# A change to a kernel

A Trainium2 kernel in raw Bass. Each change is traced through the code before it is run; then its result is given, and at the end why.

## The inputs

From the reference program:

~~~python
kernel_name = 'mk_macaron_d1_jaxref_r8_63a2c7'
_drawn_inputs = setup_inputs
def setup_inputs(seed: int=0):
    np.random.seed(seed)
    _w = jnp.asarray
    def _L0_attn_setup():
        import jax, jax.numpy as jnp
        import numpy as np
        HEADS = 16
        DIM_HEAD = 64
        key = jax.random.key(seed)
        ks = jax.random.split(key, 5)
        b, n, dim = (4, 256, 128)
        return {'x': jax.random.normal(ks[0], (b, n, dim), dtype=jnp.float32), 'Wq': jax.random.normal(ks[1], (dim, HEADS * DIM_HEAD), dtype=jnp.float32) * dim ** (-0.5), 'Wkv': jax.random.normal(ks[2], (dim, DIM_HEAD), dtype=jnp.float32) * dim ** (-0.5), 'null_kv': jax.random.normal(ks[3], (DIM_HEAD,), dtype=jnp.float32), 'Wout': jax.random.normal(ks[4], (HEADS * DIM_HEAD, dim), dtype=jnp.float32) * (HEADS * DIM_HEAD) ** (-0.5)}
    _L0_attn_in = _L0_attn_setup()
    def _L0_ffn_setup():
        import jax, jax.numpy as jnp
        import numpy as np
        N_HEADS = 16
        NUM_EXPERTS = 4
        TOP_K = 2
        D_MODEL = 128
        GATE_HID = 128
        key = jax.random.key(seed)
        ks = jax.random.split(key, 12)
        B, T, C, E = (2, 128, D_MODEL, NUM_EXPERTS)
        s = 1.0 / np.sqrt(C)
        return {'hidden_states': jax.random.normal(ks[0], (B, T, C), jnp.float32), 'Wq': jax.random.normal(ks[1], (E, C, C), jnp.float32) * s, 'bq': jnp.zeros((E, C), jnp.float32), 'Wk': jax.random.normal(ks[2], (E, C, C), jnp.float32) * s, 'bk': jnp.zeros((E, C), jnp.float32), 'Wv': jax.random.normal(ks[3], (E, C, C), jnp.float32) * s, 'bv': jnp.zeros((E, C), jnp.float32), 'Wg1': jax.random.normal(ks[4], (C, GATE_HID), jnp.float32) * s, 'bg1': jnp.zeros((GATE_HID,), jnp.float32), 'Wg2': jax.random.normal(ks[5], (GATE_HID, E), jnp.float32) / np.sqrt(GATE_HID), 'bg2': jnp.zeros((E,), jnp.float32), 'Wo': jax.random.normal(ks[6], (C, C), jnp.float32) * s, 'bo': jnp.zeros((C,), jnp.float32)}
    _L0_ffn_in = _L0_ffn_setup()
    _d = {'L0_attn_x': _L0_attn_in['x'], 'L0_attn_Wq': _L0_attn_in['Wq'], 'L0_attn_Wkv': _L0_attn_in['Wkv'], 'L0_attn_null_kv': _L0_attn_in['null_kv'], 'L0_attn_Wout': _L0_attn_in['Wout'], 'L0_ffn_Wq': _L0_ffn_in['Wq'], 'L0_ffn_bq': _L0_ffn_in['bq'], 'L0_ffn_Wk': _L0_ffn_in['Wk'], 'L0_ffn_bk': _L0_ffn_in['bk'], 'L0_ffn_Wv': _L0_ffn_in['Wv'], 'L0_ffn_bv': _L0_ffn_in['bv'], 'L0_ffn_Wg1': _L0_ffn_in['Wg1'], 'L0_ffn_bg1': _L0_ffn_in['bg1'], 'L0_ffn_Wg2': _L0_ffn_in['Wg2'], 'L0_ffn_bg2': _L0_ffn_in['bg2'], 'L0_ffn_Wo': _L0_ffn_in['Wo'], 'L0_ffn_bo': _L0_ffn_in['bo']}
    _x0 = _d['L0_attn_x']
    _d['L0_attn_x'] = jax.random.normal(jax.random.fold_in(jax.random.key(seed), 1), (2, 1024, 128), dtype=_x0.dtype)
    del _x0
    return _d
def setup_inputs(seed=0):
    import zlib
    import numpy as np
    out = dict(_drawn_inputs(seed))
    spreads = {'L0_ffn_bq': (0.0, 0.8),
     'L0_ffn_bk': (0.0, 2.0),
     'L0_ffn_bv': (0.0, 0.1),
     'L0_ffn_bg1': (0.0, 2.0),
     'L0_ffn_bg2': (0.0, 0.8),
     'L0_ffn_bo': (0.0, 0.1)}
    factors = {'L0_ffn_Wg1': 8.0}
    for name, (base, spread) in spreads.items():
        noise = np.random.default_rng([zlib.crc32(name.encode()), seed]).standard_normal(out[name].shape)
        drawn = base * np.exp(spread * noise) if base else spread * noise
        out[name] = jnp.asarray(drawn.astype(out[name].dtype))
    for name, factor in factors.items():
        out[name] = (out[name] * factor).astype(out[name].dtype)
    return out
~~~

## The kernel

This version passes the check below. Parts that the changes do not touch are left out, as marked.

~~~python
from contextlib import ExitStack
import concourse.bass as bass
from concourse import mybir
F32 = mybir.dt.float32
BF16 = mybir.dt.bfloat16
ALU = mybir.AluOpType
ACT = mybir.ActivationFunctionType
AX = mybir.AxisListType.X
P = 128
C = 128
EPS = 1e-5
def build(nc, x_in, a_wq, a_wkv, a_null, a_wout, f_wq, f_bq, f_wk, f_bk, f_wv, f_bv,
          f_wg1, f_bg1, f_wg2, f_bg2, f_wo, f_bo, out):
    B, T, _ = x_in.shape
    NT = T // P
    HALF = 512
    E = f_wq.shape[0]
    FH = 16
    FD = C // FH
# ... lines 20 to 26 stand in the diff
    KEYS = T + 1
    RING = 8
    A_LAG = 4
    MASKED = -1e30
    with ExitStack() as ctx:
        def sb(name, shape, dt=F32):
# ... lines 33 to 41 stand in the diff
        stats = sb("stats", [P, B * NT, 6])
# ... lines 43 to 56 left out
        wo_last = sb("wo_last", [P, C])
# ... lines 58 to 62 left out
        g_eq = sb("g_eq", [P, E, E])
# ... lines 64 to 71 stand in the diff
        null_sel = sb("null_sel", [P, PAIRS * AH])
# ... lines 73 to 84 left out
        def carve(shape, dt=F32):
            n = 1
            for k in shape:
                n *= k
            words = n if dt == F32 else (n + 1) // 2
            flat = arena[:, at[0]:at[0] + words]
            at[0] += words
            assert at[0] <= ARENA, at[0]
            if dt != F32:
                flat = flat.bitcast(dt)[:, 0:n]
            if len(shape) == 1:
                return flat
            names = "abcdef"[:len(shape)]
            return flat.rearrange(f"p ({' '.join(names)}) -> p {' '.join(names)}", **dict(zip(names, shape)))
# ... lines 99 to 110 left out
        kvf = carve([KEYS + 1])
        kvr = carve([KEYS + 1])
        at[0] = 0
# ... lines 114 to 121 stand in the diff
        o_unit = carve([2, HALF])
        o_last = carve([4, T // 4])
        num_last = carve([T // 4])
        den_last = carve([T // 4])
        ytmp = carve([4, C])
# ... lines 127 to 133 stand in the diff
        EXP_BANK = [0, 1, 2] * 5 + [1]
        MAX_BANK = [3, 5]
        PV_BANK = 7
        S_BANK = [3, 0]
# ... lines 138 to 141 left out
        wo_loaded = sem("wo_loaded")
# ... lines 143 to 175 left out
        const_ready = sem("const_ready")
# ... lines 177 to 196 left out
        part3_ready = sem("part3_ready")
# ... lines 198 to 217 stand in the diff
        den_ready = sem("den_ready")
# ... lines 219 to 223 left out
        STEPS = [(qh, hh, 4 * qh + k) for qh in range(2) for hh in range(2) for k in range(4)]
        NS = len(STEPS)
# ... lines 226 to 232 left out
        def q_uses(pg, first, h):
# ... lines 234 to 240 stand in the diff
        def _(sp):
            for b in range(B):
                sp.dma_start(x[:, b * NT:(b + 1) * NT, :], x_in[b].rearrange("(t p) c -> p t c", p=P)).then_inc(x_loaded[b], 16)
            for k, w in enumerate((f_wq, f_wk, f_wv)):
                sp.dma_start(w_experts[:, :, k, :], w.rearrange("e c d -> c e d")).then_inc(w_loaded, 16)
            sp.dma_start(w_experts[:, :, 3, :], f_bv.unsqueeze(0).broadcast_to([P, E, C])).then_inc(w_loaded, 16)
# ... lines 247 to 251 left out
            sp.dma_start(bg1[:, :], f_bg1.unsqueeze(1)).then_inc(w_loaded, 16)
# ... lines 253 to 331 stand in the diff
                    sp.wait_ge(proj_done, 2 * pg - 2)
                sp.dma_start(wq_pair[:, par, :], a_wq[:, bass.ds(pl * 2 * AD, 2 * AD)]).then_inc(wq_loaded[par], 16)
            def build_q_s(par, pg):
# ... lines 335 to 337 left out
                for hh in range(2):
                    rows = slice(hh * AD, (hh + 1) * AD)
# ... lines 340 to 342 left out
            def attention():
# ... lines 344 to 346 left out
                def body(b, pl, last):
                    for k in range(2):
                        pg = b * PAIRS + pl + k
                        if not (last and k == 1):
                            build_q_s((k + 1) % 2, pg + 1)
                        if not last:
                            nxt = pl + k + 2
                            load_wq(k, pg + 2, nxt % PAIRS if isinstance(nxt, int) else nxt)
# ... lines 355 to 369 left out
        def _(pool):
            nc.gpsimd.memset(ident[:, :], 1.0).then_inc(const_ready, 1)
            nc.gpsimd.memset(tri[:, :, :], 1.0).then_inc(const_ready, 1)
            pool.wait_ge(const_ready, 2)
            nc.gpsimd.affine_select(out=ident[:, :], in_=ident[:, :], compare_op=ALU.is_equal, fill=0.0, base=0,
# ... lines 375 to 381 stand in the diff
                pool.sem_inc(pool_waited, 1)
            nc.gpsimd.memset(causal[:, :], 0.0).then_inc(const_ready, 1)
            nc.gpsimd.tensor_copy(ident_bf[:, :], ident[:, :]).then_inc(const_ready, 1)
            nc.gpsimd.memset(null_sel[:, :], 0.0).then_inc(const_ready, 1)
            pool.wait_ge(const_ready, 8)
            nc.gpsimd.affine_select(out=causal[:, :], in_=causal[:, :], compare_op=ALU.is_ge, fill=MASKED, base=0,
                                    pattern=[[-1, P]], channel_multiplier=1).then_inc(const_ready, 1)
            pool.wait_ge(const_ready, 9)
            def split(f):
                for c in range(4):
                    k, s = c // 2, slice((c % 2) * HALF, (c % 2 + 1) * HALF)
                    pool.wait_ge(part1_ready, 4 * f + c + 1)
                    nc.gpsimd.tensor_tensor(qkr[:, k, s], qkf[:, k, s], parts[:, k, 0, s], ALU.subtract).then_inc(rest_ready, 1)
                for c in range(4):
                    k, s = c // 2, slice((c % 2) * HALF, (c % 2 + 1) * HALF)
                    pool.wait_ge(part2_ready, 4 * f + c + 1)
# ... lines 398 to 421 stand in the diff
                    pool.wait_ge(aw_loaded, 16 * 5)
                    for h in range(2):
                        nc.gpsimd.tensor_copy(null_sel[h * AD:(h + 1) * AD, h:h + (PAIRS - 1) * (AH + 2) + 1:AH + 2],
                                              null_col[h * AD:(h + 1) * AD, :].broadcast_to([AD, PAIRS])).then_inc(const_ready, 1)
                        pool.wait_ge(const_ready, 10 + h)
                for b in range(B):
                    split(ph * B + b)
                    if b == 0:
                        pool.wait_ge(part3_ready, 4 * (ph * B + 1))
                        pool.wait_ge(v_ready, 2 * (ph * B + 1))
                        for g in range(NB - 1):
                            prepare(g, ph * UNITS + g, g, ph == 0)
# ... lines 434 to 450 stand in the diff
                with pool.Fori(1, HB) as i:
                    body(i * NB, False)
                for i in range(HB, UNITS // NB):
                    body(i * NB, i == UNITS // NB - 1)
# ... lines 455 to 469 left out
            def attention():
                for h in range(2):
                    q_third(0, h)
                def body(pg, last):
                    for k in range(2):
                        for t in range(NS):
                            normalize(pg + k, t)
                            if t in Q_STEPS and not (last and k == 1):
                                q_third(pg + k + 1, Q_STEPS.index(t))
# ... lines 479 to 485 left out
        def _(act):
# ... lines 487 to 497 left out
            def hidden(f):
                act.wait_ge(hid_done, f + 1)
                nc.scalar.activation(hid[:, :], ps[:, GATE_BANK[f % 2], 0:1].to_broadcast([P, P]), ACT.Relu, bias=bg1[:, 0:1],
                                     scale=1.0 / T).then_inc(hid_ready, 1)
# ... lines 502 to 504 left out
            def split(f):
                for c in range(4):
# ... lines 507 to 513 stand in the diff
                    act.wait_ge(rest_ready, 4 * f + c + 1)
                    nc.scalar.activation(parts[:, k, 1, s], qkr[:, k, s], ACT.Copy).then_inc(part2_ready, 1)
            def wait(semaphore, value):
                act.wait_ge(semaphore, value)
                act.sem_inc(act_waited, 1)
# ... lines 519 to 541 left out
            def a_exps(pg, t):
# ... lines 543 to 545 left out
                if t >= RING or not isinstance(pg, int) or pg >= 1:
                    before, pair = (t - RING, pg) if t >= RING else (NS + t - RING, pg - 1)
# ... lines 548 to 565 left out
            def attention():
# ... lines 567 to 584 left out
                def body(b, pl, switch, first, last):
                    for k in range(2):
                        pg = b * PAIRS + pl + k
                        turn = switch and k == 0
                        for t in range(NS):
                            if turn and t - 1 in P0_STEPS:
                                p0_evac(b - 1, P0_STEPS.index(t - 1), PV_BANK)
                            if t >= A_LAG:
                                a_evac(pg, t - A_LAG)
                            elif not (first and k == 0):
                                a_evac(pg - 1, NS + t - A_LAG)
                            if t - 1 in Q_STEPS and not (last and k == 1):
                                q_first(pg + 1, (k + 1) % 2, Q_STEPS.index(t - 1))
                            a_exps(pg, t)
                            if t - 1 in Q_STEPS and not (last and k == 1):
                                h = Q_STEPS.index(t - 1)
                                q_second(pg + 1, h, q_uses(pg, first and k == 0, h))
# ... lines 602 to 611 left out
                    p0_evac(B - 1, h, 2 + h)
# ... lines 613 to 630 stand in the diff
                    norm_std(1, 1)
# ... lines 632 to 638 left out
                if ph == 0:
# ... lines 640 to 652 stand in the diff
        @block.vector
        def _(dve):
            made = [0]
            def link(ins):
                made[0] += 1
                ins.then_inc(dve_link, 1)
                dve.wait_ge(dve_link, made[0])
# ... lines 660 to 681 left out
            def gating(f, b):
# ... lines 683 to 704 left out
                for e in range(E):
# ... lines 706 to 711 left out
                    else:
                        nc.vector.scalar_tensor_tensor(bm, be, ge, bm, ALU.mult, ALU.add)
                        ins = nc.vector.scalar_tensor_tensor(wm, we, ge, wm, ALU.mult, ALU.add)
# ... lines 715 to 718 left out
            def project(f, b):
                dve.wait_ge(mix_ready, f + 1)
                for c in range(4):
# ... lines 722 to 726 left out
                    nc.vector.tensor_scalar(qkf[:, k, s], ps[:, 2 + c, :], b_mix[:, b, k:k + 1], None, ALU.add).then_inc(qkf_ready, 1)
                for g in range(2):
                    dve.wait_ge(vproj_done, 2 * f + g + 1)
                    for t in range(4):
                        ins = nc.vector.tensor_tensor(
                            v_all[:, b * FH:(b + 1) * FH, 4 * g + t, :],
# ... lines 733 to 766 stand in the diff
                dve.wait_ge(wo_loaded, 16 * 6)
# ... lines 768 to 831 left out
            def attention():
# ... lines 833 to 837 left out
                def body(b, pl, switch, first, last):
                    for k in range(2):
                        pg = b * PAIRS + pl + k
                        turn = switch and k == 0
                        before = (b - 1, PAIRS - 1) if turn else (b, pl + k - 1)
                        for t in range(NS):
                            a_maximum(pg, t)
                            if t >= A_LAG:
                                a_evac(pg, t - A_LAG)
                            elif not (first and k == 0):
                                a_evac(pg - 1, NS + t - A_LAG)
                            if t >= 2:
                                a_recip(pg, b, pl + k, t - 2)
                            elif not (first and k == 0):
                                a_recip(pg - 1, *before, NS + t - 2)
                            if t - 1 == V0_STEPS[-1] and not (first and k == 0):
                                o_evac(pg - 1, before[1], 0)
                            if t - 1 in Q_STEPS and not (last and k == 1):
                                q_rests(pg + 1, Q_STEPS.index(t - 1))
                            if t - 1 == V1_STEPS[-1] and not (first and k == 0):
                                o_evac(pg - 1, before[1], 1)
                            if turn and t - 1 in Y_STEPS:
                                add_out(b - 1, Y_STEPS.index(t - 1), PV_BANK)
# ... lines 861 to 877 left out
            def ffn(ph):
# ... lines 879 to 881 left out
                if ph == 0:
                    gating(0, 0)
# ... lines 884 to 897 stand in the diff
                if ph == 0:
# ... lines 899 to 909 left out
        def _(pe):
# ... lines 911 to 925 left out
            def project(f, b):
# ... lines 927 to 930 left out
                for c in range(4):
                    nc.tensor.matmul(ps[:, 2 + c, :], w_mix[:, b, c // 2, :], xnT[:, b, (c % 2) * HALF:(c % 2 + 1) * HALF],
                                     start=True, stop=True).then_inc(qk_done, 1)
                for g in range(2):
                    for t in range(4):
# ... lines 936 to 987 stand in the diff
                    pe.wait_ge(on_ready[0], 2 * ph + g + 1)
# ... lines 989 to 993 left out
            def finish_1(ph):
                pe.wait_ge(on_ready[1], 2 * ph + 2)
                pe.wait_ge(x_ready, 8 * ph + 2)
                for k in range(NT):
                    ins = nc.tensor.matmul(ps[:, Y_BANK[k // 2], k % 2 * C:(k % 2 + 1) * C], num[0:P - LR, 1, k * P:(k + 1) * P],
                                           wo[0:P - LR, :], start=k % 2 == 0, stop=False, skip_group_check=True)
                ins.then_inc(y_started, 1)
            def finish_last(ph):
# ... lines 1002 to 1008 stand in the diff
# ... lines 1009 to 1028 left out
            def a_score_tile(pg, b, par, t):
# ... lines 1030 to 1036 left out
                for c0 in range(0, n, HALF):
                    c1 = min(n, c0 + HALF)
                    m0, m1 = max(c0, 1 + qt * P), c1
                    bank = S_BANK[t % 2] + c0 // HALF
# ... lines 1041 to 1057 left out
            def a_values(pg, b, qh, k0, part):
                nk = 4 * (qh + 1)
                if part == 0:
                    last = [s for s in range(NS) if STEPS[s][0] == qh][-1]
# ... lines 1062 to 1085 left out
            def attention():
# ... lines 1087 to 1098 left out
                def body(b, pl, switch, first, last):
# ... lines 1100 to 1156 left out
            def ffn(ph):
# ... lines 1158 to 1163 left out
                    project(0, 0)
# ... lines 1165 to 1183 stand in the diff
                    pe.wait_ge(xnT_ready, 2 * B + 2)
# ... lines 1185 to 1211 left out
~~~

## The check

Each version is built for the chip and then run in the instruction-level simulator with its race detector on. The run must end, and the outputs must be finite and agree with the reference within bounds. A version can fail by a data race, a semaphore race, a deadlock, NaN or inf, wrong values, a read of memory that it has not written, or a refusal by the build. The simulator fills memory that was never written with NaN and refuses most reads of bytes that still belong to an earlier tile. The race detector takes semaphore waits and drains, with what follows from them, as order. Queue order serves between TensorE's matmuls and transposes, except in the row-tile case below; on another engine it does not order a compute instruction's write after an earlier compute instruction's read, whatever the distance. It also counts as data races, when nothing orders them, two engines on one PSUM bank and 32-partition quadrant, reads included; two matmuls from different row tiles of one tiling mode into one bank and quadrant; and two Pool instructions in which different Q7 cores both read or both write the same 16 partitions, the cores being counted from each operand's start partition. A wait on an engine's compute instruction covers its earlier compute instructions. Most reads of SBUF or PSUM bytes last written under another tensor's name are refused, padding included.

## Change 1, to the kernel above

~~~diff
--- before.py
+++ after.py
@@ -20,7 +20,10 @@
     F_SCALE = float(FD) ** -0.5
     UNITS = B * FH
     NB = 4
-    SHIFT = 6
+    AHEAD = 2
+    PRODUCTS = ((0, 0), (0, 1), (0, 2), (1, 0), (1, 1), (2, 0))
+    SR = len(PRODUCTS) * FD
+    ROWS = P // 2
     AH, AD = 16, a_wkv.shape[1]
     PAIRS = AH // 2
     A_SCALE = float(AD) ** -0.5
@@ -33,9 +36,9 @@
             return ctx.enter_context(nc.sbuf_tensor(name, shape, dt))
         def sem(name):
             return ctx.enter_context(nc.semaphore(name))
-        q_parts_dram = nc.dram_tensor("q_parts_dram", [UNITS, 3, FD, T], BF16)
-        k_parts_dram = nc.dram_tensor("k_parts_dram", [UNITS, 3, FD, T], BF16)
-        o_dram = nc.dram_tensor("o_dram", [UNITS, FD, 2, 4, HALF], F32)
+        stack_dram = nc.dram_tensor("stack_dram", [UNITS, len(PRODUCTS), FD, 2, T], BF16)
+        max_dram = nc.dram_tensor("max_dram", [NB, P, 32], BF16)
+        o_dram = nc.dram_tensor("o_dram", [UNITS // 2, 4, 2, 2 * FD, HALF], F32)
         x = sb("x", [P, B * NT, C])
         xn = sb("xn", [P, NT, C])
         xnT = sb("xnT", [P, B, T])
@@ -64,8 +67,8 @@
         g_s = sb("g_s", [P, 8, E])
         gate = sb("gate", [P, B, E])
         neg_max = sb("neg_max", [P, NB, NT])
-        max_parts = sb("max_parts", [P, 32], BF16)
-        max_T = sb("max_T", [P, 32], BF16)
+        max_parts = sb("max_parts", [P, 2, 32], BF16)
+        max_T = sb("max_T", [P, 2, 32], BF16)
         wkv2 = sb("wkv2", [P, 2, AD])
         wout = sb("wout", [P, PAIRS, C])
         null_col = sb("null_col", [P, 1])
@@ -114,8 +117,7 @@
         qkf = carve([2, T])
         qkr = carve([2, T])
         at[0] = Q_S_AT
-        q_stack = carve([NB, T], BF16)
-        k_stack = carve([NB, T], BF16)
+        stack = carve([NB, 2, T], BF16)
         v_unit = carve([NB, NT, 32])
         parts = carve([2, 3, T], BF16)
         v_all = carve([UNITS, NT, FD])
@@ -127,7 +129,7 @@
         assert at[0] <= PROBS_T_AT
         at[0] = PROBS_T_AT
         probs = carve([2 * NT, HALF])
-        o_all = carve([B, 2, 2, T])
+        o_all = carve([B, 4, 2, HALF])
         num = carve([B, T])
         den = carve([B, T])
         ps = ctx.enter_context(nc.psum_tensor("ps", [P, 8, HALF], F32))
@@ -198,20 +200,22 @@
         parts_stored = sem("parts_stored")
         pool_waited = sem("pool_waited")
         stacks_loaded = [sem(f"stacks_loaded_{g}") for g in range(NB)]
-        rows_zeroed = sem("rows_zeroed")
         stacks_clear = sem("stacks_clear")
         v_unit_ready = sem("v_unit_ready")
         max_scores = sem("max_scores")
         max_read = sem("max_read")
         max_T_ready = sem("max_T_ready")
-        max_link = sem("max_link")
-        max_rows = sem("max_rows")
+        max_hi = sem("max_hi")
+        max_lo = sem("max_lo")
+        max_written = [sem(f"max_written_{g}") for g in range(NB)]
+        max_rows = [sem(f"max_rows_{g}") for g in range(NB)]
         scores_done = sem("scores_done")
         probs_ready = sem("probs_ready")
         pv_done = sem("pv_done")
         o_ready = sem("o_ready")
         o_stored = [sem(f"o_stored_{g}") for g in range(2)]
         o_loaded = [sem(f"o_loaded_{b}") for b in range(B)]
+        last_clear = sem("last_clear")
         last_loaded = sem("last_loaded")
         last_ready = sem("last_ready")
         y_started = sem("y_started")
@@ -234,7 +238,8 @@
             return (2 if first else 4 * pg + 1) + h
         N_USES = sum(len(v) for v in USES)
         HB = FH // NB + 1
-        LR = NB * FD
+        LR = 2 * FD
+        PAIRS_B = FH // 2
         TB = 2 * NT
         block = ctx.enter_context(nc.Block())
         @block.sync
@@ -253,79 +258,94 @@
             sp.dma_start(bg2[:, :], f_bg2.unsqueeze(0).broadcast_to([P, E])).then_inc(w_loaded, 16)
             sp.dma_start(wo[:, :], f_wo).then_inc(wo_loaded, 16)
             for k in range(4):
-                sp.dma_start(wo_last[k * LR:(k + 1) * LR, :], f_wo[P - LR:P, :]).then_inc(wo_loaded, 16)
+                sp.dma_start(wo_last[32 * k:32 * k + LR, :], f_wo[P - LR:P, :]).then_inc(wo_loaded, 16)
             sp.dma_start(bo[:, :], f_bo.unsqueeze(0).broadcast_to([P, C])).then_inc(wo_loaded, 16)
             for h in range(2):
                 sp.dma_start(wkv2[:, h, :], a_wkv).then_inc(aw_loaded, 16)
                 sp.dma_start(null_col[h * AD:(h + 1) * AD, :], a_null.unsqueeze(1)).then_inc(aw_loaded, 16)
             sp.dma_start(wout[:, :, :], a_wout.rearrange("(p q) c -> q p c", q=P)).then_inc(aw_loaded, 16)
-            sp.sem_inc(max_rows, 16)
+            for s in range(2):
+                sp.sem_inc(o_stored[s], 16)
             def store_parts(f, b):
                 for i, part_ready in enumerate((part1_ready, part2_ready, part3_ready)):
                     sp.wait_ge(part_ready, 4 * f + 4)
-                    for k, dram in enumerate((q_parts_dram, k_parts_dram)):
-                        sp.dma_start(dram.ap()[b * FH:(b + 1) * FH, i],
-                                     parts[:, k, i, :]).then_inc(parts_stored, 16)
-            def load_stacks(g, u, ul, first):
-                if not first:
-                    sp.wait_ge(scores_done, TB * u - TB * (NB - 1))
-                sp.dma_start(q_stack[0:72, g, :],
-                             q_parts_dram.ap()[bass.ds(ul, 1)].rearrange("u i d t -> u (i d) t").broadcast_to([3, 3 * FD, T])
-                             ).then_inc(stacks_loaded[g], 16)
-                for j in range(3):
-                    sp.dma_start(k_stack[24 * j:24 * j + 24, g, :],
-                                 k_parts_dram.ap()[bass.ds(ul, 1), j].broadcast_to([3, FD, T])).then_inc(stacks_loaded[g], 16)
-            def store_o(g, u, ul):
-                sp.wait_ge(o_ready, u + 1)
-                for q in range(4):
-                    sp.dma_start(o_dram.ap()[bass.ds(ul, 1), :, :, q, :].rearrange("u d k c -> (u d k) c"),
-                                 o_unit[32 * q:32 * q + 2 * FD, g % 2, :]).then_inc(o_stored[g % 2], 16)
-            def max_rows_in(g, u):
-                sp.wait_ge(max_T_ready, u + 1)
-                for part in range(2):
-                    for blk in range(4):
-                        sp.dma_start(
-                            q_stack[96 + part:97 + part, g, :].rearrange("p (t b c) -> p t b c", t=NT, b=4)[:, :, blk, :],
-                            max_T[32 * blk + NT * part:32 * blk + NT * part + NT, :]).then_inc(max_rows, 16)
+                    for p, pair in enumerate(PRODUCTS):
+                        for k in range(2):
+                            if pair[k] == i:
+                                sp.dma_start(stack_dram.ap()[b * FH:(b + 1) * FH, p, :, k, :],
+                                             parts[:, k, i, :]).then_inc(parts_stored, 16)
+            def load_stack(g, it, ul):
+                if not isinstance(it, int) or it >= 1:
+                    sp.wait_ge(scores_done, TB * NB * it + TB * g + TB - TB * NB)
+                for h in range(2):
+                    sp.dma_start(stack[h * ROWS:h * ROWS + SR, g, :, :].rearrange("p k t -> p (k t)"),
+                                 stack_dram.ap()[bass.ds(ul, 1)].rearrange("u i d k t -> (u i d) (k t)")
+                                 ).then_inc(stacks_loaded[g], 16)
+            def max_rows_out(g, it):
+                sp.wait_ge(max_T_ready, NB * it + g + 1)
+                if not isinstance(it, int) or it >= 1:
+                    sp.wait_ge(max_rows[g], 64 * it)
+                sp.dma_start(max_dram.ap()[g], max_T[:, g % 2, :]).then_inc(max_written[g], 16)
+            def max_rows_in(g, it):
+                sp.wait_ge(max_written[g], 16 * it + 16)
+                for h in range(2):
+                    for k in range(2):
+                        row, j0 = h * ROWS + SR + k, k * NT + h * NT // 2
+                        sp.dma_start(stack[row:row + 1, g, 0, h * HALF:(h + 1) * HALF].rearrange("p (t b c) -> p t b c", t=NT // 2, b=4),
+                                     max_dram.ap()[g].rearrange("(b j) c -> j b c", b=4)[j0:j0 + NT // 2].unsqueeze(0)
+                                     ).then_inc(max_rows[g], 16)
+            def store_o(s, it, pl):
+                sp.wait_ge(o_ready, 2 * it + s + 1)
+                sp.dma_start(o_dram.ap()[bass.ds(pl, 1)].rearrange("n q k r c -> (n q k r) c"),
+                             o_unit[:, s, :]).then_inc(o_stored[s], 16)
             def ffn(ph):
+                i0 = ph * UNITS // NB
                 for b in range(B):
                     store_parts(ph * B + b, b)
-                    sp.wait_ge(parts_stored, 96 * (B * ph + b + 1))
+                    sp.wait_ge(parts_stored, 16 * 2 * len(PRODUCTS) * (B * ph + b + 1))
                     if b == 0:
-                        sp.wait_ge(stacks_clear, 5 * ph + 4)
+                        sp.wait_ge(stacks_clear, 3 * ph + 1)
                         for g in range(NB):
-                            load_stacks(g, ph * UNITS + g, g, ph == 0)
-                max_rows_in(0, ph * UNITS)
-                def load_o(b, u0, u1, stored):
-                    for par in range(2):
-                        sp.wait_ge(o_stored[par], 32 * UNITS * ph + 64 * ((stored + 1 - par) // 2))
-                    sp.dma_start(o_all[(u0 - b * FH) * FD:(u1 - b * FH) * FD, b].rearrange("p k a t -> p (k a t)"),
-                                 o_dram.ap()[u0:u1].rearrange("u d k q c -> (u d) (k q c)")).then_inc(o_loaded[b], 16)
-                def body(ul, first, last):
+                            load_stack(g, i0, g)
+                max_rows_out(0, i0)
+                max_rows_in(0, i0)
+                def load_o(n):
+                    b, m = n // PAIRS_B, n % PAIRS_B
+                    sp.wait_ge(o_stored[n % 2], 16 * (i0 + n // 2 + 1) + 16)
+                    sp.dma_start(o_all[LR * m:LR * m + LR, b].rearrange("p q k c -> p (q k) c"),
+                                 o_dram.ap()[n].rearrange("q k r c -> r (q k) c")).then_inc(o_loaded[b], 16)
+                def body(i, first, last):
                     for g in range(NB):
-                        u = ph * UNITS + ul + g
+                        after = (i0 + i + 1, 0) if g == NB - 1 else (i0 + i, g + 1)
+                        if not (first and g == 0) and not (last and g > 0):
+                            load_stack((g - 1) % NB, i0 + i + (1 if g else 0), i * NB + (g + NB - 1))
                         if not (last and g == NB - 1):
-                            max_rows_in((g + 1) % NB, u + 1)
-                        if isinstance(ul, int) and ul == HB * NB and g == 0:
-                            load_o(0, 0, FH, ul - 1)
-                        if last and g == 1:
-                            load_o(1, FH, UNITS - NB, ul)
-                        if not (first and g == 0):
-                            store_o((g - 1) % NB, u - 1, ul + g - 1)
-                        if not last:
-                            load_stacks(g, u + NB, ul + g + NB, False)
+                            max_rows_out(after[1], after[0])
+                        if g == 0 and not first:
+                            store_o(1, i0 + i - 1, i * 2 - 1)
+                        if g == 2:
+                            store_o(0, i0 + i, i * 2)
+                        if not (last and g == NB - 1):
+                            max_rows_in(after[1], after[0])
+                        if isinstance(i, int) and i == HB - 1 and g < 2:
+                            for n in range(g * PAIRS_B // 2, (g + 1) * PAIRS_B // 2):
+                                load_o(n)
+                        if isinstance(i, int) and i > HB - 1 and g == 1:
+                            load_o(2 * i - 1)
+                        if isinstance(i, int) and i >= HB - 1 and g == 3:
+                            load_o(2 * i)
                 body(0, True, False)
-                with sp.Fori(1, HB) as i:
-                    body(i * NB, False, False)
-                for i in range(HB, UNITS // NB):
-                    body(i * NB, False, i == UNITS // NB - 1)
-                store_o(NB - 1, (ph + 1) * UNITS - 1, UNITS - 1)
-                for par in range(2):
-                    sp.wait_ge(o_stored[par], 32 * UNITS * (ph + 1))
+                with sp.Fori(1, HB - 1) as i:
+                    body(i, False, False)
+                for i in range(HB - 1, UNITS // NB):
+                    body(i, False, i == UNITS // NB - 1)
+                store_o(1, i0 + UNITS // NB - 1, UNITS // 2 - 1)
+                sp.wait_ge(o_stored[1], 16 * (i0 + UNITS // NB) + 16)
+                sp.wait_ge(last_clear, 1)
                 for k in range(4):
                     s = slice((k % 2) * (T // 4), (k % 2 + 1) * (T // 4))
-                    sp.dma_start(o_last[k * LR:(k + 1) * LR, :, :],
-                                 o_dram.ap()[UNITS - NB:UNITS].rearrange("u d k q c -> (u d) (k q) c")[:, k // 2::2, s]
+                    sp.dma_start(o_last[32 * k:32 * k + LR, :, :],
+                                 o_dram.ap()[UNITS // 2 - 1, k // 2 * 2:k // 2 * 2 + 2].rearrange("a k r c -> r (a k) c")[:, :, s]
                                  ).then_inc(last_loaded, 16)
             def load_wq(par, pg, pl):
                 if not isinstance(pg, int) or pg >= 2:
@@ -375,7 +395,7 @@
                                     pattern=[[-1, P]], channel_multiplier=1).then_inc(const_ready, 1)
             nc.gpsimd.affine_select(out=tri[:, :, :], in_=tri[:, :, :], compare_op=ALU.is_ge, fill=0.0, base=-1,
                                     pattern=[[1, E], [-1, E]], channel_multiplier=0).then_inc(const_ready, 1)
-            nc.gpsimd.memset(max_parts[:, :], 0.0).then_inc(const_ready, 1)
+            nc.gpsimd.memset(max_parts[:, :, :], 0.0).then_inc(const_ready, 1)
             pool.wait_ge(const_ready, 5)
             def wait(semaphore, value):
                 pool.wait_ge(semaphore, value)
@@ -398,24 +418,33 @@
                     nc.gpsimd.tensor_tensor(parts[:, k, 2, s], qkr[:, k, s], parts[:, k, 1, s], ALU.subtract).then_inc(part3_ready, 1)
             def prepare(g, u, ul, first):
                 if not first:
-                    wait(scores_done, TB * u - TB * (NB - 1))
                     wait(pv_done, NT // 2 * u - NT // 2 * (NB - 1))
-                nc.gpsimd.memset(q_stack[96:98, g, :], 0.0).then_inc(rows_zeroed, 1)
-                wait(rows_zeroed, u + 1)
-                nc.gpsimd.tensor_copy(v_unit[:, g, :, 0:2 * FD:2],
+                c0 = g % 2 * FD
+                nc.gpsimd.tensor_copy(v_unit[:, g, :, c0:c0 + FD],
                                       v_all[:, bass.ds(ul, 1), :, :].rearrange("p u k d -> p (u k) d")).then_inc(v_unit_ready, 1)
                 wait(v_unit_ready, u + 1)
+            def max_split(g, u):
+                wait(max_read, 2 + NT * u + NT)
+                if not isinstance(u, int) or u >= 2:
+                    wait(max_T_ready, u - 1)
+                hi, lo = max_parts[:, g % 2, 0:NT], max_parts[:, g % 2, NT:2 * NT]
+                nc.gpsimd.tensor_copy(hi, neg_max[:, g, :]).then_inc(max_hi, 1)
+                wait(max_hi, u + 1)
+                nc.gpsimd.tensor_tensor(lo, neg_max[:, g, :], hi, ALU.subtract).then_inc(max_lo, 1)
+                wait(max_lo, u + 1)
             def clear_stacks(ph):
                 if ph:
                     pool.wait_ge(a_scores, NS * PAIRS * B)
-                nc.gpsimd.memset(q_stack[:, :, :], 0.0).then_inc(stacks_clear, 1)
-                nc.gpsimd.memset(k_stack[:, :, :], 0.0).then_inc(stacks_clear, 1)
+                nc.gpsimd.memset(stack[:, :, 1, :], 1.0).then_inc(stacks_clear, 1)
                 nc.gpsimd.memset(v_unit[:, :, :, :], 0.0).then_inc(stacks_clear, 1)
-                pool.wait_ge(stacks_clear, 5 * ph + 3)
-                nc.gpsimd.memset(k_stack[96:98, :, :], 1.0).then_inc(stacks_clear, 1)
-                pool.wait_ge(stacks_clear, 5 * ph + 4)
-                nc.gpsimd.memset(v_unit[:, :, :, 1:2 * FD:2], 1.0).then_inc(stacks_clear, 1)
-                pool.wait_ge(stacks_clear, 5 * ph + 5)
+                pool.wait_ge(stacks_clear, 3 * ph + 2)
+                for g in range(NB):
+                    c0 = 2 * FD + g % 2 * FD
+                    ins = nc.gpsimd.memset(v_unit[:, g, :, c0:c0 + FD], 1.0)
+                ins.then_inc(stacks_clear, 1)
+                pool.wait_ge(stacks_clear, 3 * ph + 3)
+                if ph == 0:
+                    nc.gpsimd.memset(o_last[:, :, :], 1.0).then_inc(last_clear, 1)
             def ffn(ph):
                 clear_stacks(ph)
                 if ph == 0:
@@ -434,17 +463,21 @@
                 pool.wait_ge(part3_ready, 4 * B * (ph + 1))
                 pool.wait_ge(v_ready, 2 * B * (ph + 1))
                 def sums():
-                    pool.wait_ge(o_loaded[0], 16 * (ph + 1))
+                    pool.wait_ge(o_loaded[0], 16 * PAIRS_B * (ph + 1))
                     for g in range(2):
                         s = slice(g * HALF, (g + 1) * HALF)
                         for kind, total in ((1, den), (0, num)):
-                            nc.gpsimd.tensor_tensor(total[:, 0, s], o_all[:, 0, kind, 0, s], o_all[:, 0, kind, 1, s],
+                            nc.gpsimd.tensor_tensor(total[:, 0, s], o_all[:, 0, 2 * g, kind, :], o_all[:, 0, 2 * g + 1, kind, :],
                                                     ALU.add).then_inc(den_ready, 1)
                     pool.wait_ge(den_ready, 4 * (ph + 1))
+                max_split(0, ph * UNITS)
                 def body(ul, last):
                     for g in range(NB):
+                        if not (last and g == NB - 1):
+                            max_split((g + 1) % NB, ph * UNITS + ul + g + 1)
                         if not last or g == 0:
-                            prepare((g - 1) % NB, ph * UNITS + ul + g - 1 + NB, ul + g - 1 + NB, False)
+                            prepare((g - 1) % NB, ph * UNITS + ul + g - 1 + NB, ul + g - 1 + NB,
+                                    ph == 0 and isinstance(ul, int) and ul + g == 0)
                         if isinstance(ul, int) and ul == HB * NB and g == 1:
                             sums()
                 body(0, False)
@@ -507,7 +540,7 @@
                     k, s = c // 2, slice((c % 2) * HALF, (c % 2 + 1) * HALF)
                     act.wait_ge(qkf_ready, 4 * f + c + 1)
                     if f:
-                        act.wait_ge(parts_stored, 96 * f)
+                        act.wait_ge(parts_stored, 16 * 2 * len(PRODUCTS) * f)
                     nc.scalar.activation(parts[:, k, 0, s], qkf[:, k, s], ACT.Copy).then_inc(part1_ready, 1)
                 for c in range(4):
                     k, s = c // 2, slice((c % 2) * HALF, (c % 2 + 1) * HALF)
@@ -613,18 +646,21 @@
                 hidden(B)
                 gate_exp(B)
                 split(B)
-            def evacuate(g, u):
-                act.wait_ge(pv_done, NT // 2 * u + NT // 2)
-                act.wait_ge(o_stored[g % 2], 32 * (u - g % 2))
-                nc.scalar.activation(o_unit[:, g % 2, :], ps[:, PV_BANK, :], ACT.Copy).then_inc(o_ready, 1)
-            def exps(g, u, first):
+            def evacuate(s, it):
+                act.wait_ge(pv_done, NT // 2 * NB * it + NT // 2 * (2 * s + 2))
+                act.wait_ge(o_stored[s], 16 * it + 16)
+                nc.scalar.activation(o_unit[:, s, :], ps[:, PV_BANK, :], ACT.Copy).then_inc(o_ready, 1)
+            def exps(g, it, first):
+                u = NB * it + g
                 for t in range(TB):
                     act.wait_ge(scores_done, TB * u + t + 1)
                     if t % 4 == 0 and not first:
                         act.wait_ge(pv_done, NT // 2 * u - NT // 2 + t // 4 + 1)
                     nc.scalar.activation(probs[:, t, :], ps[:, EXP_BANK[t], :], ACT.Exp, scale=F_SCALE).then_inc(probs_ready, 1)
-                    if t == 4 and not first:
-                        evacuate((g - 1) % NB, u - 1)
+                    if t == 4 and g == 0 and not first:
+                        evacuate(1, it - 1)
+                    if t == 4 and g == 2:
+                        evacuate(0, it)
             def ffn(ph):
                 if ph == 0:
                     norm_std(0, 0)
@@ -640,13 +676,14 @@
                     split(0)
                 gate_exp(ph * B + 1)
                 split(ph * B + 1)
-                def body(ul, first):
+                i0 = ph * UNITS // NB
+                def body(it, first):
                     for g in range(NB):
-                        exps(g, ph * UNITS + ul + g, first and g == 0)
-                body(0, True)
+                        exps(g, it, first and g == 0)
+                body(i0, True)
                 with act.Fori(1, UNITS // NB) as i:
-                    body(i * NB, False)
-                evacuate(NB - 1, ph * UNITS + UNITS - 1)
+                    body(i + i0, False)
+                evacuate(1, i0 + UNITS // NB - 1)
             ffn(0)
             attention()
             ffn(1)
@@ -733,34 +770,37 @@
                             ps[:, 6 + g, t * C:(t + 1) * C].rearrange("p (h d) -> p h d", d=FD),
                             w_mix[:, b, 3, :].rearrange("p (h d) -> p h d", d=FD), ALU.add)
                     ins.then_inc(v_ready, 1)
-            def maxima(g, u):
+            def max_transpose(g, it):
+                dve.wait_ge(max_lo, NB * it + g + 1)
+                if g >= 2:
+                    dve.wait_ge(max_written[g - 2], 16 * it + 16)
+                elif not isinstance(it, int) or it >= 1:
+                    dve.wait_ge(max_written[g + 2], 16 * it)
+                nc.vector.transpose(max_T[:, g % 2, :], max_parts[:, g % 2, :]).then_inc(max_T_ready, 1)
+            def maxima(g, it, first):
+                u = NB * it + g
                 for t in range(NT):
                     dve.wait_ge(max_scores, NT * u + t + 1)
                     bank = MAX_BANK[t % 2]
                     nc.vector.tensor_reduce(neg_max[:, g, t:t + 1], ps[:, bank:bank + 2, :].rearrange("p a b -> p (a b)"), AX,
                                             ALU.max, negate=True).then_inc(max_read, 1)
-                dve.wait_ge(max_read, 2 + NT * u + NT)
-                nc.vector.tensor_copy(max_parts[:, 0:NT], neg_max[:, g, :]).then_inc(max_link, 1)
-                dve.wait_ge(max_link, 2 * u + 1)
-                nc.vector.tensor_tensor(max_parts[:, NT:2 * NT], neg_max[:, g, :], max_parts[:, 0:NT], ALU.subtract).then_inc(max_link, 1)
-                dve.wait_ge(max_link, 2 * u + 2)
-                dve.wait_ge(max_rows, 128 * u + 16)
-                nc.vector.transpose(max_T[:, :], max_parts[:, :]).then_inc(max_T_ready, 1)
+                    if t == 1 and not first:
+                        max_transpose((g - 1) % NB, it if g else it - 1)
             def recip_0(ph, g):
                 dve.wait_ge(den_ready, 4 * (ph + 1))
                 s = slice(g * HALF, (g + 1) * HALF)
                 nc.vector.reciprocal(den[:, 0, s], den[:, 0, s]).then_inc(den_rec, 1)
             def normalize_1(ph, g):
-                dve.wait_ge(o_loaded[1], 16 * (ph + 1))
+                dve.wait_ge(o_loaded[1], 16 * (PAIRS_B - 1) * (ph + 1))
                 s, r = slice(g * HALF, (g + 1) * HALF), slice(0, P - LR)
-                link(nc.vector.tensor_tensor(den[r, 1, s], o_all[r, 1, 1, 0, s], o_all[r, 1, 1, 1, s], ALU.add))
-                nc.vector.tensor_tensor(num[r, 1, s], o_all[r, 1, 0, 0, s], o_all[r, 1, 0, 1, s], ALU.add)
+                link(nc.vector.tensor_tensor(den[r, 1, s], o_all[r, 1, 2 * g, 1, :], o_all[r, 1, 2 * g + 1, 1, :], ALU.add))
+                nc.vector.tensor_tensor(num[r, 1, s], o_all[r, 1, 2 * g, 0, :], o_all[r, 1, 2 * g + 1, 0, :], ALU.add)
                 link(nc.vector.reciprocal(den[r, 1, s], den[r, 1, s]))
                 nc.vector.tensor_tensor(num[r, 1, s], num[r, 1, s], den[r, 1, s], ALU.mult).then_inc(on_ready[1], 1)
             def normalize_last(ph):
                 dve.wait_ge(last_loaded, 64 * (ph + 1))
-                link(nc.vector.tensor_tensor(den_last[:, :], o_last[:, 2, :], o_last[:, 3, :], ALU.add))
-                nc.vector.tensor_tensor(num_last[:, :], o_last[:, 0, :], o_last[:, 1, :], ALU.add)
+                link(nc.vector.tensor_tensor(den_last[:, :], o_last[:, 1, :], o_last[:, 3, :], ALU.add))
+                nc.vector.tensor_tensor(num_last[:, :], o_last[:, 0, :], o_last[:, 2, :], ALU.add)
                 link(nc.vector.reciprocal(den_last[:, :], den_last[:, :]))
                 nc.vector.tensor_tensor(num_last[:, :], num_last[:, :], den_last[:, :], ALU.mult).then_inc(last_ready, 1)
             def finish(f, b):
@@ -884,14 +924,18 @@
                     project(0, 0)
                 gating(ph * B + 1, 1)
                 project(ph * B + 1, 1)
-                with dve.Fori(0, HB) as i:
+                i0 = ph * UNITS // NB
+                for g in range(NB):
+                    maxima(g, i0, g == 0)
+                with dve.Fori(1, HB) as i:
                     for g in range(NB):
-                        maxima(g, ph * UNITS + i * NB + g)
+                        maxima(g, i + i0, False)
                 for i in range(HB, UNITS // NB):
                     for g in range(NB):
-                        maxima(g, ph * UNITS + i * NB + g)
+                        maxima(g, i0 + i, False)
                     if i < HB + 2:
                         recip_0(ph, i - HB)
+                max_transpose(NB - 1, i0 + UNITS // NB - 1)
                 for g in range(2):
                     normalize_1(ph, g)
                 finish(ph * B, 0)
@@ -936,52 +980,54 @@
                         ins = nc.tensor.matmul(ps[:, 6 + g, t * C:(t + 1) * C], xnT[:, b, (4 * g + t) * P:(4 * g + t + 1) * P],
                                                w_mix[:, b, 2, :], start=True, stop=True)
                     ins.then_inc(vproj_done, 1)
-            def max_tile(g, u, t):
+            def max_tile(g, it, t):
+                u = NB * it + g
                 if t == 0:
-                    pe.wait_ge(stacks_loaded[g], 64 // NB * (u - g) + 64)
-                    pe.wait_ge(rows_zeroed, u + 1)
+                    pe.wait_ge(stacks_loaded[g], 32 * it + 32)
                 pe.wait_ge(max_read, NT * u + t + 1)
                 bank = MAX_BANK[t % 2]
-                for h in range(2):
-                    ins = nc.tensor.matmul(ps[:, bank + h, :], q_stack[:, g, t * P:(t + 1) * P],
-                                           k_stack[:, g, h * HALF:(h + 1) * HALF], start=True, stop=True)
+                for h in (1, 0):
+                    rows = slice(h * ROWS, h * ROWS + SR)
+                    ins = nc.tensor.matmul(ps[:, bank + h, :], stack[rows, g, 0, t * P:(t + 1) * P],
+                                           stack[rows, g, 1, h * HALF:(h + 1) * HALF], start=True, stop=True)
                 ins.then_inc(max_scores, 1)
-            def score_tile(g, u, kt, h):
+            def score_tile(g, it, kt, h):
+                u = NB * it + g
                 if kt == 0 and h == 0:
-                    pe.wait_ge(max_rows, 128 * u + 128 + 16)
+                    pe.wait_ge(max_rows[g], 64 * it + 64)
                 t = 2 * kt + h
+                rows = slice(h * ROWS, h * ROWS + SR + 2)
                 bank = EXP_BANK[t]
                 before = max([s for s in range(t) if EXP_BANK[s] == bank] + [max(s for s in range(TB) if EXP_BANK[s] == bank) - TB
                                                                              if t < 3 else -TB])
                 pe.wait_ge(probs_ready, TB + TB * u + before + 1)
-                ins = nc.tensor.matmul(ps[:, bank, :], k_stack[:, g, kt * P:(kt + 1) * P],
-                                       q_stack[:, g, h * HALF:(h + 1) * HALF], start=True, stop=True)
+                ins = nc.tensor.matmul(ps[:, bank, :], stack[rows, g, 1, kt * P:(kt + 1) * P],
+                                       stack[rows, g, 0, h * HALF:(h + 1) * HALF], start=True, stop=True)
                 ins.then_inc(scores_done, 1)
-            def values(g, u, j):
+            def values(g, it, j):
+                u = NB * it + g
                 if j == 0:
                     pe.wait_ge(v_unit_ready, u + 1)
-                    pe.wait_ge(o_ready, u)
+                    if g % 2 == 0 and not (isinstance(it, int) and 2 * it + g // 2 == 0):
+                        pe.wait_ge(o_ready, 2 * it + g // 2)
                 pe.wait_ge(probs_ready, TB + TB * u + 4 * j + 4)
                 for t in range(4 * j, 4 * j + 4):
-                    col = 32 * (t % 4)
+                    col = 32 * (t % 2 * 2 + t // 2 % 2)
                     ins = nc.tensor.matmul(ps[col:col + 32, PV_BANK, :], v_unit[:, g, t // 2, :], probs[:, t, :],
-                                           start=j == 0, stop=j == NT // 2 - 1)
+                                           start=j == 0 and g % 2 == 0, stop=j == NT // 2 - 1 and g % 2 == 1)
                 ins.then_inc(pv_done, 1)
-            LAG = 2
-            def unit(g, u, first, ahead):
+            def unit(g, it, first, ahead):
                 for kt in range(NT):
-                    score_tile(g, u, kt, 0)
-                    if kt < NT - SHIFT and ahead > 0:
-                        max_tile((g + 1) % NB, u + 1, SHIFT + kt)
-                    elif kt >= NT - SHIFT and ahead > 1:
-                        max_tile((g + 2) % NB, u + 2, kt - (NT - SHIFT))
-                    score_tile(g, u, kt, 1)
+                    score_tile(g, it, kt, 0)
+                    if ahead:
+                        max_tile((g + AHEAD) % NB, it + (g + AHEAD) // NB, kt)
+                    score_tile(g, it, kt, 1)
                     if kt % 2 == 1:
                         j = kt // 2 - 1
                         if j >= 0:
-                            values(g, u, j)
+                            values(g, it, j)
                         elif not first:
-                            values((g - 1) % NB, u - 1, NT // 2 - 1)
+                            values((g - 1) % NB, it if g else it - 1, NT // 2 - 1)
             def finish_0(ph):
                 pe.wait_ge(wo_loaded, 16 * 6)
                 for g in range(2):
@@ -1002,7 +1048,7 @@
                 pe.wait_ge(y_started, ph + 1)
                 pe.wait_ge(last_ready, ph + 1)
                 for k in range(NT):
-                    r = slice(k // 2 * LR, (k // 2 + 1) * LR)
+                    r = slice(k // 2 * 32, k // 2 * 32 + LR)
                     ins = nc.tensor.matmul(ps[:, Y_BANK[k // 2], k % 2 * C:(k % 2 + 1) * C], num_last[r, (k % 2) * P:(k % 2 + 1) * P],
                                            wo_last[r, :], start=False, stop=k % 2 == 1, skip_group_check=True)
                     if k % 4 == 3:
@@ -1165,19 +1211,18 @@
                 project(ph * B + 1, 1)
                 pe.wait_ge(qkf_ready, 4 * B * (ph + 1))
                 pe.wait_ge(v_ready, 2 * B * (ph + 1))
-                u0 = ph * UNITS
-                for t in range(NT):
-                    max_tile(0, u0, t)
-                for t in range(SHIFT):
-                    max_tile(1, u0 + 1, t)
+                i0, last = ph * UNITS // NB, (ph + 1) * UNITS // NB - 1
+                for g in range(AHEAD):
+                    for t in range(NT):
+                        max_tile(g, i0, t)
                 for g in range(NB):
-                    unit(g, u0 + g, g == 0, NB)
+                    unit(g, i0, g == 0, True)
                 with pe.Fori(1, UNITS // NB - 1) as i:
                     for g in range(NB):
-                        unit(g, i * NB + (u0 + g), False, NB)
+                        unit(g, i + i0, False, True)
                 for g in range(NB):
-                    unit(g, u0 + UNITS - NB + g, False, NB - 1 - g)
-                values(NB - 1, u0 + UNITS - 1, NT // 2 - 1)
+                    unit(g, last, False, g + AHEAD < NB)
+                values(NB - 1, last, NT // 2 - 1)
                 finish_0(ph)
                 if ph == 0:
                     norm_T(B, 0, 5)
~~~

### Trace

1. Hunks, in order.
- Constants: `SHIFT` goes; `AHEAD`, `PRODUCTS` (6 pairs), `SR`=48, `ROWS`=64 come. Here T=1024, NT=8, UNITS=32, FD=8, TB=16.
- DRAM: `stack_dram`, `max_dram`, and `o_dram` by unit pair.
- `max_parts`/`max_T` double. `stack` replaces `q_stack`/`k_stack`; `o_all` is reshaped.
- Semaphores: `max_hi`, `max_lo`, `max_written[4]`, `max_rows[4]`, `last_clear` in; `rows_zeroed`, `max_link` out. `LR` becomes 16.
- SP: parts stores, stack loads, max rows through DRAM, paired output stores and loads.
- Pool: `max_split`, new clears, `sums` indices.
- ACT: evacuation once per pair.
- DVE: a delayed `max_transpose`, new normalize indices.
- PE: 64-row tiles, pair accumulation in bank 7, max tiles two units ahead, `finish_last` rows.

2. Sizes. `stack` takes 4·2·1024 bf16, equal to the two old stacks. `o_all` is 2·4·2·512 = 8192 words, as 2·2·2·1024 was. SBUF grows by 128 bytes per partition, so space is no matter.

3. Parts. Each (p,k) has one part i, so 12 stores per f give 192; SP and ACT both use `16 * 2 * len(PRODUCTS)`. Dropped products (1,2),(2,1),(2,2) are third-order bf16 remainders, too small to move values.

4. Are all stack rows that PE reads written? `load_stack` fills rows 0–47 and 64–111, both k. `score_tile` reads 50 rows from 0 or 64. On the key side, rows 48, 49, 112 and 113 come from `memset(stack[:, :, 1, :], 1.0)`, which the loads await with `3*ph+1`. On the query side `max_rows_in` writes row `h*ROWS+SR+k`, columns of half h, exactly the half that `score_tile` reads. `max_tile` reads only SR rows. Nothing is unwritten.

5. Max layout. A 32×32 transpose gives `max_T[32b+j,c] = max_parts[32b+c,j]`. Viewed `(b j) c -> j b c` from j0=8k+4h, four j's land at column 128t+32b+c. Hi and lo are columns 0–7 and 8–15. The mapping is right.

6. Max buffers. `max_split(u)` rewrites `max_parts[g%2]` after `max_T_ready >= u-1`, so transpose u-2 is done. `max_T[g%2]` is rewritten after `max_written` of u-2: g=2,it=0 awaits `max_written[0]` 16; g=0,it=1 awaits `max_written[2]` 16. `max_dram[g]` is rewritten after `max_rows[g]` 64·it, four DMAs per unit. Could `neg_max[g]` be overwritten under Pool? DVE awaits `max_lo` of u in maxima of u+1, long before u+4.

7. Stack reuse. In iteration i, g=1 loads slot 0 for i+1 after scores_done 64(i+1)+16-64 = 64i+16, which is unit 0 finished. g=0 loads slot 3, ul=4i+3, after 64i. At i=7 only slot 3, unit 31, loads. Max tiles of a unit precede its scores on PE, so that wait covers both readers. `max_rows_in` for a unit follows its load's wait on the same SP stream, so the earlier scores are done there too.

8. Row tiles. Different row tiles of one tiling mode may not meet in one bank and quadrant unordered. `max_tile` puts h=0 in bank 3 or 5 and h=1 in 4 or 6, so each bank keeps its row tile. Scores alternate: t=0 (row 0) and t=3 (row 64) share bank 0; `probs_ready` orders them through the exp. For t=15, bank 1, before=13; next unit's t=1 awaits 15. `max_scores` is raised by the h=0 matmul after h=1; the Trainium skill's TensorE page has matmuls completing in program order. `finish_last` uses a 32-row tile per `Y_BANK[k//2]`, after the `y_started` wait.

9. Pair accumulation. Column `32*(h*2 + kt%2)` gives q=2h+a. `start` at j=0 of the even unit hits each quadrant once; the odd unit adds. Even v columns are 0–7 and 16–23, odd 8–15 and 24–31, the rest zero from the memset. The rows are kind·16 + unit·8 + d, matching `o_dram [..,4,2,2*FD,HALF]`. The even unit with j=0 awaits `o_ready` 2it+g//2; for it=0,g=2 that is 1.

10. Evacuation. `evacuate(0,it)` awaits pv_done 16it+8, reached in unit 2 at kt=1; ACT asks after t=4, whose score needs only exp t=1. `evacuate(1,it-1)` awaits 16it, reached in unit 0 at kt=1. `o_stored` starts at 16 and gains 16 per store; the wait 16·it+16 means the previous store of that half landed. The next store follows `o_ready`, so no two stores share a count in flight.

11. Does the ring deadlock? In unit u+1, PE's max tiles of u+3 reach kt=1, DVE then wants `max_lo` of u+2. Pool's `max_split(u+2)` follows `prepare` awaiting pv_done of u-1 or, at the most, u, which unit u+1 raises at kt=1. Max tile kt=4 needs max_read of t=2, behind that transpose, but values at kt=1 were already issued. SP at g=2: load slot 1 (unit 1 done), transpose of unit 3 (in unit 2 at kt=1, max tiles of the next unit 0, loaded at g=1), store_o(0) in unit 2 at t=4, then max rows 3. Each is reachable. First trip: `prepare(3)` has no wait and gives `v_unit_ready` 4. Last: the closing `max_transpose` serves g=2's `max_rows_out(3)`.

12. `recip_0` stops DVE after maxima of unit 23 until `sums` at Pool unit 21. That needs pv_done of unit 20, raised in unit 21; its max rows do not need DVE past unit 22. It closes.

13. Output loads. At i=4, g=0 and 1 load n=0..7; g=3 loads 8; i=5..7 load 9,10,11,12,13,14. o_loaded[0] is 128 and o_loaded[1] 112 per phase, as awaited; 7·16=112 rows match `P - LR`. Threshold for n=7: 16(i0+4)+16, from `store_o(1, i0+3)` at i=4, g=0. `sums` adds q=2g and 2g+1, correct.

14. The last pair. Dims (a k) give num 0 and 2, den 1 and 3; `normalize_last` agrees. It runs over 128 partitions while DMA fills 16 of every 32. In phase 0 the rest hold 1.0, ordered by `last_clear`. In phase 1 they hold 1.0 or attention's arena contents, whose layout is left out; odd values there stay in their own rows, since `finish_last` reads only `32k:32k+LR`. The bytes were written under `arena`, so no refusal follows.

15. Clears. Pool awaits 3ph+2 before writing ones; the last of four memsets raises 3ph+3. `prepare` writes columns disjoint from the ones. Phase-1 DMA over the query half follows `stacks_clear`, hence Pool's `a_scores` wait. DVE needs nothing more for `max_parts` zeros: Pool awaited `const_ready` before `max_hi`.

16. Weighing. No fault stands. The riskiest new access is the max row's trip through `max_dram` into rows 48–49 and 112–113; `pe.wait_ge(max_rows[g], 64 * it + 64)` and `sp.wait_ge(max_written[g], 16 * it + 16)` close it. The remaining doubt is the phase-1 filler rows of `o_last` and unseen arena users. The forecast is a pass.

Verdict before the run: it passes the check (chance of passing: 82 in 100).

### Result

The version passed the check. It also gave the right result on a Trainium2 chip.

## Why change 1 passed

A near version failed with a semaphore race:

~~~text
SemaphoreRace: Activation (I-2572) waits for semaphore $161 parts_stored >= 96, which can be met by SP (I-78) (incremented it to 16), SP (I-79) (incremented it to 32), SP (I-80) (incremented it to 48), SP (I-81) (incremented it to 64), SP (I-82) (incremented it to 80), SP (I-83) (incremented it to 96) and also by SP (I-85) (incremented it to 112), SP (I-86) (incremented it to 128), SP (I-87) (incremented it to 144), SP (I-88) (incremented it to 160), SP (I-90) (incremented it to 176), SP (I-91) (incremented it to 192): on hardware the wait may pass after either.
~~~

From that version to this one:

~~~diff
--- before.py
+++ after.py
@@ -216,4 +216,5 @@
         o_stored = [sem(f"o_stored_{g}") for g in range(2)]
         o_loaded = [sem(f"o_loaded_{b}") for b in range(B)]
+        last_clear = sem("last_clear")
         last_loaded = sem("last_loaded")
         last_ready = sem("last_ready")
@@ -304,5 +305,5 @@
                     sp.wait_ge(parts_stored, 16 * 2 * len(PRODUCTS) * (B * ph + b + 1))
                     if b == 0:
-                        sp.wait_ge(stacks_clear, 4 * ph + 3)
+                        sp.wait_ge(stacks_clear, 3 * ph + 1)
                         for g in range(NB):
                             load_stack(g, i0, g)
@@ -341,4 +342,5 @@
                 store_o(1, i0 + UNITS // NB - 1, UNITS // 2 - 1)
                 sp.wait_ge(o_stored[1], 16 * (i0 + UNITS // NB) + 16)
+                sp.wait_ge(last_clear, 1)
                 for k in range(4):
                     s = slice((k % 2) * (T // 4), (k % 2 + 1) * (T // 4))
@@ -436,11 +438,12 @@
                 nc.gpsimd.memset(stack[:, :, 1, :], 1.0).then_inc(stacks_clear, 1)
                 nc.gpsimd.memset(v_unit[:, :, :, :], 0.0).then_inc(stacks_clear, 1)
-                nc.gpsimd.memset(o_last[:, :, :], 1.0).then_inc(stacks_clear, 1)
-                pool.wait_ge(stacks_clear, 4 * ph + 3)
+                pool.wait_ge(stacks_clear, 3 * ph + 2)
                 for g in range(NB):
                     c0 = 2 * FD + g % 2 * FD
                     ins = nc.gpsimd.memset(v_unit[:, g, :, c0:c0 + FD], 1.0)
                 ins.then_inc(stacks_clear, 1)
-                pool.wait_ge(stacks_clear, 4 * ph + 4)
+                pool.wait_ge(stacks_clear, 3 * ph + 3)
+                if ph == 0:
+                    nc.gpsimd.memset(o_last[:, :, :], 1.0).then_inc(last_clear, 1)
             def ffn(ph):
                 clear_stacks(ph)
@@ -538,5 +541,5 @@
                     act.wait_ge(qkf_ready, 4 * f + c + 1)
                     if f:
-                        act.wait_ge(parts_stored, 96 * f)
+                        act.wait_ge(parts_stored, 16 * 2 * len(PRODUCTS) * f)
                     nc.scalar.activation(parts[:, k, 0, s], qkf[:, k, s], ACT.Copy).then_inc(part1_ready, 1)
                 for c in range(4):
~~~

The easiest place to break is the reuse of `parts`, because the change doubles the stores that read it. In `store_parts`, part 0 occurs three times on each side of `PRODUCTS`, part 1 twice and part 2 once: 6 + 4 + 2 = 12 stores, or 192 per f. ACT rewrites `parts[:, k, 0, s]` for the next f after `act.wait_ge(parts_stored, 16 * 2 * len(PRODUCTS) * f)`, which is 192 at f=1. That full total needs every store.

The near version kept `96 * f`, correct for the old six stores. Its message shows `parts_stored >= 96` reachable by I-78 to I-83, likely the six part-0 stores, and also by I-85 to I-88 and I-90, I-91, likely the four and two stores of the later parts. The message's rule: a wait that different increments can meet may pass after either. The Trainium skill's DMA page agrees that DMAs in flight sharing a semaphore can fill each other's count and that completion is not FIFO per issuing engine. ACT could then overwrite a part still being read; that damage was not run.

The `last_clear` and `stacks_clear` differences are not named by the message.

The trace in hindsight. Step 3 decided it: 12 stores, 192, and "SP and ACT both use" the product formula. It recounted correctly but did not say which overwrite the wait prevents; step 16 instead ranked the `max_dram` trip riskiest, and the message points to `parts_stored`.

One detail of step 3 is false: "(1,2),(2,1),(2,2) are third-order". (2,2) is fourth-order, smaller still, so the conclusion stands. The other counts rechecked agree, among them 64i+16, 16·it+8, 128 and 112.

Step 14 rested on the left-out arena layout for the phase-1 filler rows of `o_last`; the pass settles that doubt for the simulator, and the stated chip run gave the right result.

To carry over. When a change alters how many DMAs raise one semaphore, recount every wait on it, including those on other engines that guard reuse of the source buffer; a threshold equal to a partial total can be met by the wrong stores.
